# A change to a kernel

A Trainium2 kernel in Tile for eight cores. Each change is traced through the code before it is run; then its result is given, and at the end why.

## The inputs

From the reference program:

~~~python
kernel_name = 'mk_flamingo_gated_d1_seqx_r8_868bf6'
~~~

The reference program's inputs, by name, type and shape, before any split over the cores:

~~~text
x: bfloat16 [4, 256, 256]
ctx_512: bfloat16 [4, 256, 64]
g_xattn: bfloat16 [1]
g_ffn: bfloat16 [1]
L0_xattn_W_k: bfloat16 [64, 64]
L0_xattn_b_k: bfloat16 [64]
L0_xattn_ln_gamma: bfloat16 [256]
L0_xattn_ln_beta: bfloat16 [256]
L0_ffn_router_w: bfloat16 [256, 8]
L0_ffn_w1: bfloat16 [8, 256, 1024]
L0_ffn_w2: bfloat16 [8, 512, 256]
L0_ffn_w_gate: bfloat16 [256, 1024]
L0_ffn_w_up: bfloat16 [256, 1024]
L0_ffn_w_down: bfloat16 [1024, 256]
~~~

## The kernel

This version passes the check below.

~~~python
import concourse.bass as bass
import concourse.tile as tile
from concourse import mybir
from concourse.libnrt import PhysicalAddress, get_dma_mask_from_physical, logical_to_physical_core_id
BF = mybir.dt.bfloat16
F32 = mybir.dt.float32
I32 = mybir.dt.int32
ACT = mybir.ActivationFunctionType
ALU = mybir.AluOpType
AX = mybir.AxisListType
ENG = mybir.EngineType
C = 96
def input_shard_spec():
    batch = ("core_a", "core_b")
    return {
        "x": (batch, None, None),
        "ctx_512": (batch, None, None),
        "L0_ffn_w1": ("hbm", None, None),
        "L0_ffn_w2": ("hbm", None, None),
        "L0_ffn_w_gate": (None, "hbm"),
        "L0_ffn_w_up": (None, "hbm"),
        "L0_ffn_w_down": ("hbm", None),
    }
def kernel(tc, ins, outs):
    nc = tc.nc
    out = outs[0]
    with (
        tc.sbuf_pool(name="cst", bufs=1) as cst,
        tc.sbuf_pool(name="wk", bufs=2) as wk,
        tc.psum_pool(name="ps", bufs=1) as ps,
        tc.manual_schedule(engines={ENG.Activation, ENG.DVE, ENG.PE, ENG.Pool}),
    ):
        V, S, PE, GP = nc.vector, nc.scalar, nc.tensor, nc.gpsimd
        def sbt(name, shape, dt=F32):
            return cst.tile(shape, dt, name=name)
        def pst(tag, shape, dt=F32, bufs=2):
            return ps.tile(shape, dt, tag=tag, name="p" + tag, bufs=bufs)
        ctx_sb = sbt("ctx_sb", [128, 2, 65], BF)
        x_sb = sbt("x_sb", [128, 2, 256], BF)
        wa = sbt("wa", [64, 65], BF)
        gam = sbt("gam", [128, 256], BF)
        bet = sbt("bet", [128, 256], BF)
        rw = sbt("rw", [128, 2, 8], BF)
        gx = sbt("gx", [128, 1], BF)
        gf = sbt("gf", [128, 1], BF)
        wg = sbt("wg", [128, 2, 512], BF)
        wu = sbt("wu", [128, 2, 512], BF)
        wd = sbt("wd", [128, 4, 256], BF)
        w1 = [sbt(f"w1_{e}", [128, 2, 1024], BF) for e in range(4)]
        w2 = [sbt(f"w2_{e}", [128, 4, 256], BF) for e in range(4)]
        nc.sync.dma_start(out=ctx_sb[:, :, 0:64], in_=ins["ctx_512"][0].rearrange("(t p) d -> p t d", p=128))
        nc.sync.dma_start(out=x_sb[:], in_=ins["x"][0].rearrange("(t p) d -> p t d", p=128))
        nc.sync.dma_start(out=wa[:, 0:64], in_=ins["L0_xattn_W_k"][:, :])
        nc.sync.dma_start(out=gam[:], in_=ins["L0_xattn_ln_gamma"][:].unsqueeze(0).to_broadcast([128, 256]))
        nc.sync.dma_start(out=gx[:], in_=ins["g_xattn"][:].unsqueeze(0).to_broadcast([128, 1]))
        nc.sync.dma_start(out=bet[:], in_=ins["L0_xattn_ln_beta"][:].unsqueeze(0).to_broadcast([128, 256]))
        nc.sync.dma_start(out=gf[:], in_=ins["g_ffn"][:].unsqueeze(0).to_broadcast([128, 1]))
        nc.sync.dma_start(out=wg[:], in_=ins["L0_ffn_w_gate"].rearrange("(k p) f -> p k f", p=128))
        nc.sync.dma_start(out=wu[:], in_=ins["L0_ffn_w_up"].rearrange("(k p) f -> p k f", p=128))
        for e in range(4):
            nc.sync.dma_start(out=w1[e][:], in_=ins["L0_ffn_w1"][e].rearrange("(k p) f -> p k f", p=128))
            nc.sync.dma_start(out=w2[e][:], in_=ins["L0_ffn_w2"][e].rearrange("(k p) f -> p k f", p=128))
            if e == 0:
                nc.sync.dma_start(out=wd[:], in_=ins["L0_ffn_w_down"].rearrange("(k p) f -> p k f", p=128))
        cm = sbt("cm", [128, 2, 256], BF)
        idb = sbt("idb", [128, 128], BF)
        idh = sbt("idh", [128, 128], BF)
        tri = sbt("tri", [128, 128], BF)
        ones = sbt("ones", [128, 512], BF)
        one = ones[:, 0:128]
        iot = sbt("iot", [128, C], BF)
        e5 = sbt("e5", [128, 1])
        S.preload_act_table_set("natural_log_exp_and_others")
        V.memset(idb[:], 0.0)
        V.memset(cm[:, 0, 128:256], -1.0 / 256)
        V.memset(cm[:, 1, 0:128], -1.0 / 256)
        GP.affine_select(out=idb[:], in_=idb[:], pattern=[[-1, 128]], base=0, channel_multiplier=1, compare_op=ALU.not_equal, fill=1.0)
        for k in range(2):
            V.tensor_scalar(cm[:, k, k * 128:k * 128 + 128], idb[:], -1.0 / 256, None, ALU.add)
        V.memset(ones[:], 1.0)
        V.memset(e5[:], 1e-5)
        V.tensor_scalar(idh[:], idb[:], 0.5, None, ALU.mult)
        V.memset(ctx_sb[:, :, 64:65], 1.0)
        GP.dma_start(out=wa[:, 64:65], in_=ins["L0_xattn_b_k"][:].unsqueeze(1))
        par = GP.partition_id() % 2
        GP.dma_start(out=rw[:, :, 0:4], in_=ins["L0_ffn_router_w"][:, bass.ds(par * 4, 4)].rearrange("(k p) e -> p k e", p=128))
        GP.dma_start(out=rw[:, :, 4:8], in_=ins["L0_ffn_router_w"][:, bass.ds(4 - par * 4, 4)].rearrange("(k p) e -> p k e", p=128))
        GP.affine_select(out=tri[:], in_=one, pattern=[[1, 128]], base=0, channel_multiplier=-1, compare_op=ALU.is_gt, fill=0.0)
        GP.iota(iot[:], pattern=[[1, C]], base=0, channel_multiplier=0, allow_small_or_imprecise_dtypes=True)
        def pair(name, w, dt=F32):
            return sbt(name, [128, 2, w], dt)
        s6, mv, cx, nm1, xc = pair("s6", 6), pair("mv", 2), pair("cx", 1), pair("nm1", 1), pair("xc", 256)
        sq, v, lv, q = pair("sq", 256, BF), pair("v", 1), pair("lv", 1), pair("q", 1)
        L, nm, ex, sm = pair("L", 256), pair("nm", 1), pair("ex", 256, BF), pair("sm", 1)
        rs, rt, x1c, lx = pair("rs", 1), pair("rt", 1), pair("x1c", 256, BF), pair("lx", 8)
        hn = [sbt(f"hn{t}", [128, 256], BF) for t in range(2)]
        v2, lv2, r2 = pair("v2", 1), pair("lv2", 1), pair("r2", 1)
        drt, dr2, eT = pair("drt", 128, BF), pair("dr2", 128, BF), [sbt(f"eT{t}", [128, 2, 128], BF) for t in range(2)]
        l, m8, mk, mb, pm = pair("l", 8), pair("m8", 8), pair("mk", 4, BF), pair("mb", 4), pair("pm", 4, BF)
        av, dl, th, mh, g2 = pair("av", 1), pair("dl", 4), pair("th", 4), pair("mh", 4), pair("g2", 4, BF)
        hT = sbt("hT", [128, 2, 256], BF)
        xT = sbt("xT", [128, 2, 256], BF)
        cT = sbt("cT", [65, 256], BF)
        cc_sb = sbt("cc_sb", [128, 2, 65], BF)
        G = sbt("G", [65, 65], BF)
        M1 = sbt("M1", [65, 256], BF)
        Mg = sbt("Mg", [65, 256], BF)
        uT = [sbt(f"uT{t}", [65, 128], BF) for t in range(2)]
        cs = sbt("cs", [128, 8])
        eg, eg1, er, tgx, tgf = (sbt(n, [128, 1]) for n in ("eg", "eg1", "er", "tgx", "tgf"))
        ci = sbt("ci", [1, 1], I32)
        cf = sbt("cf", [1, 1])
        part = [sbt(f"part{t}", [128, 256], BF) for t in range(2)]
        every = sbt("every", [128, 8, 512], BF)
        o_sb = sbt("o_sb", [128, 4, 512], BF)
        plg = pst("lg", [128, 64], bufs=1)
        op = ps.tile([128, 2, 256], F32, name="op")
        def warm(n, w=512):
            for _ in range(n):
                PE.matmul(dmy[:, 0:w], lhsT=one, rhs=ones[:, 0:w], start=True, stop=True, skip_group_check=True)
        pcc = pst("u", [128, 2, 65])
        for j in range(2):
            for k in range(2):
                PE.matmul(pcc[:, j, :], lhsT=cm[:, k, j * 128:j * 128 + 128], rhs=ctx_sb[:, k, :], start=(k == 0), stop=(k == 1))
        S.copy(cc_sb[:], pcc[:])
        pcT = pst("g", [65, 256])
        for k in range(2):
            PE.matmul(pcT[:], lhsT=ctx_sb[:, k, :], rhs=cm[:, k, :], start=(k == 0), stop=(k == 1))
        V.bn_stats(s6[:, 0, :], x_sb[:, 0, :])
        V.tensor_copy(cT[:], pcT[:])
        px = [pst("s", [128, 2, 128], BF) for t in range(2)]
        for k in range(2):
            PE.transpose(px[0][:, k, :], x_sb[:, 0, k * 128:k * 128 + 128], idb[:])
        S.copy(xT[:, :, 0:128], px[0][:])
        pG = pst("g", [65, 65])
        PE.matmul(pG[:], lhsT=wa[:], rhs=wa[:], start=True, stop=True)
        V.tensor_copy(G[:], pG[:])
        for k in range(2):
            PE.transpose(px[1][:, k, :], x_sb[:, 1, k * 128:k * 128 + 128], idb[:])
        V.tensor_copy(xT[:, :, 128:256], px[1][:])
        pM = pst("g", [65, 256])
        PE.matmul(pM[:], lhsT=G[:], rhs=cT[:], start=True, stop=True)
        S.copy(M1[:], pM[:])
        V.bn_stats(s6[:, 1, :], x_sb[:, 1, :])
        for t in range(2):
            p = pst("u", [65, 128])
            for k in range(2):
                PE.matmul(p[:], lhsT=cc_sb[:, k, :], rhs=xT[:, k, t * 128:t * 128 + 128], start=(k == 0), stop=(k == 1))
            V.tensor_copy(uT[t][:], p[:])
        V.tensor_tensor(Mg[:], pM[:], gam[0:65, :], ALU.mult)
        S.activation(eg[:], gx[:], ACT.Exp, scale=2.0)
        sM = [pst("s", [128, 256]) for t in range(2)]
        for t in range(2):
            PE.matmul(sM[t][:], lhsT=uT[t][:], rhs=M1[:], start=True, stop=True)
        sG = pst("g", [128, 2, 256])
        for t in range(2):
            PE.matmul(sG[:, t, :], lhsT=uT[t][:], rhs=Mg[:], start=True, stop=True)
        dmy = pst("u", [128, 512])
        for t in range(2):
            V.bn_aggr(mv[:, t, :], s6[:, t, :])
        V.tensor_scalar(cx[:], mv[:, :, 1:2], 1e-5, 256e-6, ALU.add, ALU.mult)
        V.tensor_scalar(eg1[:], eg[:], 1.0, None, ALU.add)
        V.reciprocal(er[:], eg1[:])
        V.tensor_scalar(tgx[:], er[:], -2.0, 1.0, ALU.mult, ALU.add)
        V.scalar_tensor_tensor(nm1[:], tgx[:].unsqueeze(1).to_broadcast([128, 2, 1]), -1.0 / 256, mv[:, :, 0:1], ALU.mult, ALU.subtract)
        for t in range(2):
            GP.tensor_scalar(xc[:, t, :], x_sb[:, t, :], nm1[:, t, :], 1.0, ALU.add, ALU.mult)
        for t in range(2):
            S.activation(sq[:, t, :], sM[t][:], ACT.Square, accum_out=v[:, t, :])
            S.activation(lv[:, t, :], v[:, t, :], ACT.Ln, scale=1.0 / 256, bias=cx[:, t, :])
            S.activation(q[:, t, :], lv[:, t, :], ACT.Exp, scale=-0.5)
        for t in range(2):
            PE.matmul(op[:, t, :], lhsT=idh[:], rhs=x_sb[:, t, :], start=(t == 0), stop=False, skip_group_check=True)
        warm(3)
        for k in range(2):
            PE.matmul(plg[:, 0:8], lhsT=one, rhs=rw[:, k, :], start=(k == 0), stop=(k == 1))
        for t in range(2):
            for k in range(2):
                PE.matmul(plg[:, 8 + 8 * t:16 + 8 * t], lhsT=xT[:, k, t * 128:t * 128 + 128], rhs=rw[:, k, :], start=(k == 0), stop=(k == 1))
        for t in range(2):
            V.scalar_tensor_tensor(L[:, t, :], sG[:, t, :], q[:, t, :], bet[:], ALU.mult, ALU.add)
            V.tensor_reduce(nm[:, t, :], L[:, t, :], axis=AX.X, op=ALU.max, negate=True)
            S.activation(ex[:, t, :], L[:, t, :], ACT.Exp, bias=nm[:, t, :], accum_out=sm[:, t, :])
        warm(1, 256)
        peT = [pst("g", [128, 2, 128], BF) for t in range(2)]
        for t in range(2):
            for k in range(2):
                PE.transpose(peT[t][:, k, :], ex[:, t, k * 128:k * 128 + 128], idb[:])
            warm(1)
        V.reciprocal(rs[:, 0, :], sm[:, 0, :])
        V.tensor_copy(cs[:], plg[:, 0:8])
        V.tensor_tensor(rt[:, 0, :], tgx[:], rs[:, 0, :], ALU.mult)
        V.scalar_tensor_tensor(lx[:, 0, :], cs[:], nm1[:, 0, :], plg[:, 8:16], ALU.mult, ALU.add)
        V.scalar_tensor_tensor(x1c[:, 0, :], ex[:, 0, :], rt[:, 0, :], xc[:, 0, :], ALU.mult, ALU.add)
        S.copy(eT[0][:], peT[0][:])
        V.reciprocal(rs[:, 1, :], sm[:, 1, :])
        V.scalar_tensor_tensor(lx[:, 1, :], cs[:], nm1[:, 1, :], plg[:, 16:24], ALU.mult, ALU.add)
        V.tensor_tensor(rt[:, 1, :], tgx[:], rs[:, 1, :], ALU.mult)
        V.tensor_copy(eT[1][:], peT[1][:])
        V.scalar_tensor_tensor(x1c[:, 1, :], ex[:, 1, :], rt[:, 1, :], xc[:, 1, :], ALU.mult, ALU.add)
        for t in range(2):
            GP.tensor_scalar(drt[:, t, :], idh[:], 0.0, rt[:, t, :], ALU.add, ALU.mult)
        for t in range(2):
            S.activation(sq[:, t, :], x1c[:, t, :], ACT.Square, accum_out=v2[:, t, :])
            S.activation(lv2[:, t, :], v2[:, t, :], ACT.Ln, scale=1.0 / 256, bias=e5[:])
            S.activation(r2[:, t, :], lv2[:, t, :], ACT.Exp, scale=-0.5)
        for t in range(2):
            GP.tensor_scalar(hn[t][:], x1c[:, t, :], 0.0, r2[:, t, :], ALU.add, ALU.mult)
        for t in range(2):
            for k in range(2):
                PE.matmul(plg[:, 24 + 8 * t:32 + 8 * t], lhsT=eT[t][:, k, :], rhs=rw[:, k, :], start=(k == 0), stop=(k == 1))
        for t in range(2):
            V.scalar_tensor_tensor(l[:, t, :], plg[:, 24 + 8 * t:32 + 8 * t], rt[:, t, :], lx[:, t, :], ALU.mult, ALU.add)
        V.tensor_scalar(dr2[:, 0, :], idb[:], r2[:, 0, :], None, ALU.mult)
        for t in range(2):
            V.max(m8[:, t, :], l[:, t, :])
            PE.matmul(op[:, t, :], lhsT=drt[:, t, :], rhs=ex[:, t, :], start=False, stop=False, skip_group_check=True)
        V.tensor_tensor(mk[:], l[:, :, 0:4], m8[:, :, 1:2].to_broadcast([128, 2, 4]), ALU.is_ge)
        V.tensor_scalar(mb[:], mk[:], -512.0, 512.0, ALU.mult, ALU.add)
        warm(1)
        def h_T(t):
            ph = pst("g", [128, 2, 128])
            for k in range(2):
                PE.matmul(ph[:, k, :], lhsT=x1c[:, t, k * 128:k * 128 + 128], rhs=dr2[:, t, :], start=True, stop=True)
            (S.copy if t == 0 else V.tensor_copy)(hT[:, :, t * 128:t * 128 + 128], ph[:])
        h_T(0)
        warm(1)
        S.preload_act_table_set("silu_and_others")
        pos = plg[:, 40:48].rearrange("p (t e) -> p t e", t=2)
        cnt = plg[:, 48:52]
        PE.matmul(pos[:, 0, :], lhsT=tri[:], rhs=mk[:, 0, :], start=True, stop=True)
        PE.matmul(pos[:, 1, :], lhsT=one, rhs=mk[:, 0, :], start=True, stop=False)
        PE.matmul(pos[:, 1, :], lhsT=tri[:], rhs=mk[:, 1, :], start=False, stop=True)
        V.tensor_tensor(pm[:], mb[:], pos, ALU.add)
        V.tensor_scalar(dr2[:, 1, :], idb[:], r2[:, 1, :], None, ALU.mult)
        sel = [sbt(f"sel{t}", [128, 4, C], BF) for t in range(2)]
        selg = [sbt(f"selg{t}", [128, 4, C], BF) for t in range(2)]
        hs = sbt("hs", [128, 2, 4 * C], BF)
        st = [sbt(f"st{t}", [C, 4, 128], BF) for t in range(2)]
        bc = [128, 4, C]
        def select(eng, t, io):
            return eng.tensor_tensor(sel[t][:], io[:].unsqueeze(1).to_broadcast(bc), pm[:, t, :].unsqueeze(2).to_broadcast(bc), ALU.is_equal)
        def weigh(eng, t):
            return eng.tensor_tensor(selg[t][:], sel[t][:], g2[:, t, :].unsqueeze(2).to_broadcast(bc), ALU.mult)
        h_T(1)
        select(V, 0, iot)
        select(V, 1, iot)
        PE.matmul(cnt, lhsT=one, rhs=mk[:, 0, :], start=True, stop=False)
        PE.matmul(cnt, lhsT=one, rhs=mk[:, 1, :], start=False, stop=True)
        def shared_up(c):
            pg = pst("g", [128, 2, 256])
            pu = pst("u", [128, 2, 256])
            for (pp, w) in ((pg, wg), (pu, wu)):
                for f in range(2):
                    cc = (c * 2 + f) * 128
                    for k in range(2):
                        PE.matmul(pp[:, f, :], lhsT=w[:, k, cc:cc + 128], rhs=hT[:, k, :], start=(k == 0), stop=(k == 1))
            sg = wk.tile([128, 2, 256], BF, name="sg")
            S.activation(sg[:], pg[:], ACT.Silu)
            return sg, pu
        def shared_mul(sg, pu):
            ac = wk.tile([128, 2, 256], BF, name="ac")
            V.scalar_tensor_tensor(ac[:], sg[:], tgf[:], pu[:], ALU.mult, ALU.mult)
            return ac
        def shared_down(c, ac, fs_=(0, 1)):
            for f in fs_:
                for t in range(2):
                    PE.matmul(op[:, t, :], lhsT=ac[:, f, t * 128:t * 128 + 128], rhs=wd[:, c * 2 + f, :], start=False, stop=False, skip_group_check=True)
        acs = []
        def expert_up(e, hs, pre=None):
            pg = pst("g", [128, 4, C])
            pu = pst("u", [128, 4, C])
            for (pp, o) in ((pg, 0), (pu, 512)):
                for f in range(4):
                    for k in range(2):
                        PE.matmul(pp[:, f, :], lhsT=w1[e][:, k, o + f * 128:o + f * 128 + 128], rhs=hs[:, k, e * C:e * C + C], start=(k == 0), stop=(k == 1))
            sg = wk.tile([128, 4, C], BF, name="esg")
            S.activation(sg[:], pg[:], ACT.Silu)
            if pre:
                acs.append(pre())
            ac = wk.tile([128, 4, C], BF, name="eac")
            V.tensor_tensor(ac[:], sg[:], pu[:], ALU.mult)
            return ac
        def expert_down(e, ac):
            p = pst("s", [C, 256])
            for f in range(4):
                PE.matmul(p[:], lhsT=ac[:, f, :], rhs=w2[e][:, f, :], start=(f == 0), stop=(f == 3))
            y = wk.tile([C, 256], BF, name="y")
            (S.copy if e % 2 == 1 else V.tensor_copy)(y[:], p[:])
            return y
        def scatter(e, y):
            for t in range(2):
                PE.matmul(op[:, t, :], lhsT=st[t][:, e, :], rhs=y[:], start=False, stop=(e == 3), skip_group_check=True)
        sg0, pu0 = shared_up(0)
        S.activation(tgf[:], gf[:], ACT.Tanh)
        V.tensor_reduce(cf[:], cnt[0:1, :], axis=AX.X, op=ALU.max)
        V.tensor_tensor(av[:], m8[:, :, 0:1], m8[:, :, 1:2], ALU.add)
        V.scalar_tensor_tensor(dl[:], av[:].to_broadcast([128, 2, 4]), -0.5, l[:, :, 0:4], ALU.mult, ALU.add)
        V.tensor_copy(ci[:], cf[:])
        for t in range(2):
            S.activation(th[:, t, :], dl[:, t, :], ACT.Tanh, scale=r2[:, t, :])
        pgt = [pst("s", [128, 4 * C]) for k in range(2)]
        for k in range(2):
            for t in range(2):
                PE.matmul(pgt[k][:], lhsT=hn[t][:, k * 128:k * 128 + 128], rhs=sel[t][:].rearrange("p e c -> p (e c)"), start=(t == 0), stop=(t == 1))
        V.tensor_scalar(mh[:], mk[:], 0.5, tgf[:], ALU.mult, ALU.mult)
        V.scalar_tensor_tensor(g2[:], th[:], 1.0, mh[:], ALU.add, ALU.mult)
        for t in range(2):
            weigh(GP, t)
        S.copy(hs[:, 0, :], pgt[0][:])
        V.tensor_copy(hs[:, 1, :], pgt[1][:])
        ac0 = shared_mul(sg0, pu0)
        sg1, pu1 = shared_up(1)
        a = [None] * 4
        y = [None] * 4
        a[0] = expert_up(0, hs, pre=lambda: shared_mul(sg1, pu1))
        ac1 = acs[0]
        shared_down(0, ac0)
        a[1] = expert_up(1, hs)
        y[0] = expert_down(0, a[0])
        pst_ = pst("s", [C, 8, 128], BF)
        for t in range(2):
            for e in range(4):
                PE.transpose(pst_[:, 4 * t + e, :], selg[t][:, e, :], idb[:])
        S.copy(st[0][:], pst_[:, 0:4, :])
        V.tensor_copy(st[1][:], pst_[:, 4:8, :])
        a[2] = expert_up(2, hs)
        y[1] = expert_down(1, a[1])
        scatter(0, y[0])
        a[3] = expert_up(3, hs)
        y[2] = expert_down(2, a[2])
        scatter(1, y[1])
        shared_down(1, ac1, (0,))
        y[3] = expert_down(3, a[3])
        shared_down(1, ac1, (1,))
        scatter(2, y[2])
        scatter(3, y[3])
        most = nc.values_load(ci[:], engines=(ENG.PE, ENG.Activation, ENG.DVE), min_val=0, max_val=256)
        fb = tc.alloc_semaphore("overflow")
        fg, fu, fs = pst("g", [128, 512]), pst("u", [128, 512]), pst("s", [128, 512])
        fsb = fs[:].bitcast(BF)
        io, hr = sbt("io", [128, C], BF), sbt("hr", [128, 2, 4 * C], BF)
        fsg, fac, fy = sbt("fsg", [128, 4, C], BF), sbt("fac", [128, 4, C], BF), sbt("fy", [C, 256], BF)
        with tc.If(most > C, preferred_fallthrough_block=False):
            finished = {}
            with tc.tile_critical(name="overflow", done=finished):
                n = 0
                def step(eng, *fns):
                    nonlocal n
                    eng.wait_ge(fb, n)
                    for f in fns:
                        i = f()
                    i.then_inc(fb, 1)
                    n += 1
                for r in range(1, -(-256 // C)):
                    step(V, lambda: V.tensor_scalar(io[:], iot[:], float(r * C), None, ALU.add))
                    step(V, *[lambda t=t: select(V, t, io) for t in range(2)])
                    step(V, *[lambda t=t: weigh(V, t) for t in range(2)])
                    for k in range(2):
                        step(PE, *[lambda t=t: PE.matmul(fs[:, 0:4 * C], lhsT=hn[t][:, k * 128:k * 128 + 128], rhs=sel[t][:].rearrange("p e c -> p (e c)"), start=(t == 0), stop=(t == 1)) for t in range(2)])
                        step(V, lambda: V.tensor_copy(hr[:, k, :], fs[:, 0:4 * C]))
                    for t in range(2):
                        step(PE, *[lambda e=e: PE.transpose(fsb[0:C, e * 128:e * 128 + 128], selg[t][:, e, :], idb[:]) for e in range(4)])
                        step(V, lambda: V.tensor_copy(st[t][:].rearrange("p e c -> p (e c)"), fsb[0:C, 0:512]))
                    for e in range(4):
                        step(PE, *[lambda pp=pp, o=o, f=f, k=k: PE.matmul(pp[:, f * C:f * C + C], lhsT=w1[e][:, k, o + f * 128:o + f * 128 + 128], rhs=hr[:, k, e * C:e * C + C], start=(k == 0), stop=(k == 1)) for (pp, o) in ((fg, 0), (fu, 512)) for f in range(4) for k in range(2)])
                        step(S, lambda: S.activation(fsg[:].rearrange("p f c -> p (f c)"), fg[:, 0:4 * C], ACT.Silu))
                        step(V, lambda: V.tensor_tensor(fac[:].rearrange("p f c -> p (f c)"), fsg[:].rearrange("p f c -> p (f c)"), fu[:, 0:4 * C], ALU.mult))
                        step(PE, *[lambda f=f: PE.matmul(fs[0:C, 0:256], lhsT=fac[:, f, :], rhs=w2[e][:, f, :], start=(f == 0), stop=(f == 3)) for f in range(4)])
                        step(V, lambda: V.tensor_copy(fy[:], fs[0:C, 0:256]))
                        step(PE, *[lambda t=t: PE.matmul(op[:, t, :], lhsT=st[t][:, e, :], rhs=fy[:], start=False, stop=False, skip_group_check=True) for t in range(2)])
                finished[(fb, n)] = [io, hr, fsg, fac, fy, fg, fu, fs, op, *sel, *selg, *st, iot, pm, g2, *hn, idb, *w1, *w2]
        S.copy(part[0][:], op[:, 0, :])
        S.copy(part[1][:], op[:, 1, :])
        with tc.collective(replica_groups=[list(range(8))], shared_outs=[every[:]], sems=4) as cc:
            for arm in tc.SwitchCoreId([ENG.Pool, ENG.DVE, ENG.SP], n=256):
                base = arm.logical - arm.logical % 8
                r = arm.logical % 8
                dst = logical_to_physical_core_id(base, arm.node_id_4)
                def lane(q, t):
                    return cc.sems[0 if q == 1 else 1 if q < 4 else 2 + t]
                if r != 0:
                    pa = PhysicalAddress.from_phys(dst, node_id=arm.node_id_4)
                    for t in range(2):
                        cc.remote_dma(every[:, r, t * 256:t * 256 + 256], part[t][:], remote_sem=lane(r, t), pid=pa.pnc, routing_id=arm.pa.rid,
                                      dma_engine_mask=get_dma_mask_from_physical(int(arm) % 128, dst))
                else:
                    def total(qs, n):
                        return n * sum(bin(get_dma_mask_from_physical(logical_to_physical_core_id(base + q, arm.node_id_4), dst)).count("1") for q in qs)
                    cc.wait_entry_barrier(synchronizes=[every[:]])
                    cc.wait_inc(cc.sems[0], total([1], 2), acquire=[every[:, 1, :]])
                    for t in range(2):
                        V.tensor_tensor(o_sb[:, 0, t * 256:t * 256 + 256], part[t][:], every[:, 1, t * 256:t * 256 + 256], ALU.add)
                    nc.sync.dma_start(out=out[0].rearrange("(t p) d -> p t d", p=128), in_=o_sb[:, 0, :].rearrange("p (t d) -> p t d", t=2))
                    cc.wait_inc(cc.sems[1], total([2, 3], 2), acquire=[every[:, 2:4, :]])
                    V.tensor_tensor(o_sb[:, 1, :], every[:, 2, :], every[:, 3, :], ALU.add)
                    nc.sync.dma_start(out=out[1].rearrange("(t p) d -> p t d", p=128), in_=o_sb[:, 1, :].rearrange("p (t d) -> p t d", t=2))
                    for t in range(2):
                        c0, c1 = t * 256, t * 256 + 256
                        cc.wait_inc(cc.sems[2 + t], total([4, 5, 6, 7], 1), acquire=[every[:, 4:8, c0:c1]])
                        V.tensor_tensor(o_sb[:, 2:4, c0:c1], every[:, 4:8:2, c0:c1], every[:, 5:8:2, c0:c1], ALU.add)
                        nc.sync.dma_start(out=out[2:4, t * 128:t * 128 + 128, :].rearrange("b p d -> p b d"), in_=o_sb[:, 2:4, c0:c1])
~~~

## The check

Each version is built for the chip and then run in the instruction-level simulator with its race detector on. The run must end, and the outputs must be finite and agree with the reference within bounds. A version can fail by a data race, a semaphore race, a deadlock, NaN or inf, wrong values, a read of memory that it has not written, or a refusal by the build. The simulator fills memory that was never written with NaN and refuses most reads of bytes that still belong to an earlier tile. Tile gives a tile its slot at its first write; tiles of one tag take their slots in the order in which the code first writes them, while other ready work may be reordered; a deadlock over slots is found when the kernel is built. The race detector takes semaphore waits and drains, with what follows from them, as order. Queue order serves between TensorE's matmuls and transposes, except in the row-tile case below; on another engine it does not order a compute instruction's write after an earlier compute instruction's read, whatever the distance. It also counts as data races, when nothing orders them, two engines on one PSUM bank and 32-partition quadrant, reads included; two matmuls from different row tiles of one tiling mode into one bank and quadrant; and two Pool instructions in which different Q7 cores both read or both write the same 16 partitions, the cores being counted from each operand's start partition. A wait on an engine's compute instruction covers its earlier compute instructions. Most reads of SBUF or PSUM bytes last written under another tensor's name are refused, padding included.

## Change 1, to the kernel above

~~~diff
--- before.py
+++ after.py
@@ -111,8 +111,8 @@
         ci = sbt("ci", [1, 1], I32)
         cf = sbt("cf", [1, 1])
         part = [sbt(f"part{t}", [128, 256], BF) for t in range(2)]
-        every = sbt("every", [128, 8, 512], BF)
-        o_sb = sbt("o_sb", [128, 4, 512], BF)
+        every = sbt("every", [128, 4, 512], BF)
+        o_sb = sbt("o_sb", [128, 1, 512], BF)
         plg = pst("lg", [128, 64], bufs=1)
         op = ps.tile([128, 2, 256], F32, name="op")
         def warm(n, w=512):
@@ -372,31 +372,41 @@
                 finished[(fb, n)] = [io, hr, fsg, fac, fy, fg, fu, fs, op, *sel, *selg, *st, iot, pm, g2, *hn, idb, *w1, *w2]
         S.copy(part[0][:], op[:, 0, :])
         S.copy(part[1][:], op[:, 1, :])
-        with tc.collective(replica_groups=[list(range(8))], shared_outs=[every[:]], sems=4) as cc:
+        with tc.collective(replica_groups=[list(range(8))], shared_outs=[every[:]], shared_ins=[p[:] for p in part], sems=4) as cc:
             for arm in tc.SwitchCoreId([ENG.Pool, ENG.DVE, ENG.SP], n=256):
+                me = int(arm) % 128
                 base = arm.logical - arm.logical % 8
                 r = arm.logical % 8
-                dst = logical_to_physical_core_id(base, arm.node_id_4)
-                def lane(q, t):
-                    return cc.sems[0 if q == 1 else 1 if q < 4 else 2 + t]
-                if r != 0:
-                    pa = PhysicalAddress.from_phys(dst, node_id=arm.node_id_4)
-                    for t in range(2):
-                        cc.remote_dma(every[:, r, t * 256:t * 256 + 256], part[t][:], remote_sem=lane(r, t), pid=pa.pnc, routing_id=arm.pa.rid,
-                                      dma_engine_mask=get_dma_mask_from_physical(int(arm) % 128, dst))
+                def core(q):
+                    return logical_to_physical_core_id(base + q, arm.node_id_4)
+                def pnc(q):
+                    return PhysicalAddress.from_phys(core(q), node_id=arm.node_id_4).pnc
+                def engines(q, to):
+                    return bin(get_dma_mask_from_physical(core(q), core(to))).count("1")
+                if r == 0:
+                    cc.wait_entry_barrier(synchronizes=[every[:]])
+                    for t in range(2):
+                        c0, c1 = t * 256, t * 256 + 256
+                        cc.wait_inc(cc.sems[t], engines(1, 0) + engines(2, 0), acquire=[every[:, 0:2, c0:c1]])
+                        V.tensor_tensor(o_sb[:, 0, c0:c1], part[t][:], every[:, 0, c0:c1], ALU.add)
+                    nc.sync.dma_start(out=out[0].rearrange("(t p) d -> p t d", p=128), in_=o_sb[:, 0, :].rearrange("p (t d) -> p t d", t=2))
+                    nc.sync.dma_start(out=out[1].rearrange("(t p) d -> p t d", p=128), in_=every[:, 1, :].rearrange("p (t d) -> p t d", t=2))
+                    for t in range(2):
+                        c0, c1 = t * 256, t * 256 + 256
+                        cc.wait_inc(cc.sems[2 + t], engines(4, 0) + engines(6, 0), acquire=[every[:, 2:4, c0:c1]])
+                        nc.sync.dma_start(out=out[2:4, t * 128:t * 128 + 128, :].rearrange("b p d -> p b d"), in_=every[:, 2:4, c0:c1])
+                elif r == 1:
+                    for t in range(2):
+                        cc.remote_dma(every[:, 0, t * 256:t * 256 + 256], part[t][:], remote_sem=cc.sems[t], pid=pnc(0), routing_id=arm.pa.rid,
+                                      dma_engine_mask=get_dma_mask_from_physical(me, core(0)))
+                elif r % 2:
+                    for t in range(2):
+                        cc.remote_sem_update(cc.sems[t], pid=pnc(r - 1), routing_id=arm.pa.rid, release_for_reading=[part[t][:]],
+                                             dma_engine_mask=get_dma_mask_from_physical(me, core(r - 1)))
                 else:
-                    def total(qs, n):
-                        return n * sum(bin(get_dma_mask_from_physical(logical_to_physical_core_id(base + q, arm.node_id_4), dst)).count("1") for q in qs)
-                    cc.wait_entry_barrier(synchronizes=[every[:]])
-                    cc.wait_inc(cc.sems[0], total([1], 2), acquire=[every[:, 1, :]])
-                    for t in range(2):
-                        V.tensor_tensor(o_sb[:, 0, t * 256:t * 256 + 256], part[t][:], every[:, 1, t * 256:t * 256 + 256], ALU.add)
-                    nc.sync.dma_start(out=out[0].rearrange("(t p) d -> p t d", p=128), in_=o_sb[:, 0, :].rearrange("p (t d) -> p t d", t=2))
-                    cc.wait_inc(cc.sems[1], total([2, 3], 2), acquire=[every[:, 2:4, :]])
-                    V.tensor_tensor(o_sb[:, 1, :], every[:, 2, :], every[:, 3, :], ALU.add)
-                    nc.sync.dma_start(out=out[1].rearrange("(t p) d -> p t d", p=128), in_=o_sb[:, 1, :].rearrange("p (t d) -> p t d", t=2))
-                    for t in range(2):
-                        c0, c1 = t * 256, t * 256 + 256
-                        cc.wait_inc(cc.sems[2 + t], total([4, 5, 6, 7], 1), acquire=[every[:, 4:8, c0:c1]])
-                        V.tensor_tensor(o_sb[:, 2:4, c0:c1], every[:, 4:8:2, c0:c1], every[:, 5:8:2, c0:c1], ALU.add)
-                        nc.sync.dma_start(out=out[2:4, t * 128:t * 128 + 128, :].rearrange("b p d -> p b d"), in_=o_sb[:, 2:4, c0:c1])
+                    for t in range(2):
+                        cc.wait_inc(cc.sems[t], engines(r + 1, r), acquire=[part[t][:]], block_collective=True)
+                        cc.remote_dma_fused([bass.RemoteDMATransfer(
+                            srcs=[bass.Src(part[t][:]), bass.Src(part[t][:], pnc=pnc(r + 1))],
+                            dsts=[bass.Dst(every[:, r // 2, t * 256:t * 256 + 256], rid=arm.pa.rid, pnc=pnc(0), write_sem=cc.sems[(0 if r == 2 else 2) + t].sem)],
+                            dma_engine_mask=get_dma_mask_from_physical(me, core(0)), alu_op=bass.HOSTGEN_ALU_ADD)])
~~~

### Trace

1. The hunks, in order.
 - `every` goes from [128, 8, 512] to [128, 4, 512] BF, and `o_sb` from [128, 4, 512] to [128, 1, 512] BF. Both are in the SBUF pool `cst`, one tile per name.
 - The collective gains `shared_ins=[p[:] for p in part]`; `sems=4` stays.
 - `me`, `core`, `pnc` and `engines` replace `dst`, `lane`, `pa` and `total`.
 - The r == 0 arm keeps two DVE adds and drops the adds for out[1] to out[3]. Its output DMAs for those read `every`.
 - The r == 1 arm still sends `part`, now to slot 0, on sems[0] and sems[1].
 - Arms r = 3, 5, 7 only update semaphores on core r-1.
 - Arms r = 2, 4, 6 wait for that, then issue one fused DMA per t, with two sources and an add. No PSUM bank changes.

2. Space. `every` falls from 8192 to 4096 bytes per partition and `o_sb` from 4096 to 1024. The total shrinks by 7168 bytes, so space closes.

3. Slots of `every`. r = 1 writes `every[:, 0, ...]`. The fused DMA writes `every[:, r // 2, ...]`: r = 2 gives 1, r = 4 gives 2, r = 6 gives 3. Four writers have four different slots, each with t = 0 on columns 0:256 and t = 1 on 256:512. All 4 × 512 columns are written before use, and index 3 is the last of the shape. No two remote writes overlap and none is out of bounds.

4. Which sums reach which rows? `input_shard_spec` gives `"x": (batch, None, None)` over core_a and core_b; the old code paired 0+1, 2+3, 4+5 and 6+7. In the new code core 0 adds its `part[t]` to slot 0 from core 1, giving out[0]. Core 2 adds its own part and that of `pnc(r + 1)`, core 3, giving slot 1 and out[1]. Cores 4 and 6 do the same with 5 and 7, giving slots 2 and 3, which go to `out[2:4]`. The pairing is unchanged.

5. Shapes and dtypes of the output DMAs. `every[:, 1, :]` rearranged with t = 2 is [128, 2, 256], matching out[1] as p t d. `every[:, 2:4, c0:c1]` is [128, 2, 256], and `out[2:4, t*128:t*128+128, :]` as p b d is [128, 2, 256]. `every` is BF, as `o_sb` was, so these SP copies introduce no cast that was not already in the source dtype. `o_sb[:, 0, ...]` is the only index left on a middle extent of 1.

6. Semaphores on core 0, in numbers. Let m(q) be the number of engines in the mask from core q to core 0. sems[0] gets m(1) from core 1's t = 0 transfer and m(2) from core 2's, since `write_sem=cc.sems[(0 if r == 2 else 2) + t].sem` gives index 0. The wait is `engines(1, 0) + engines(2, 0)`, the whole sum. sems[1] is the same for t = 1. sems[2] gets m(4) and m(6) for t = 0, and sems[3] the same for t = 1, each awaited once in full.
 - Can the wait pass early through a mixture of arrivals? The target equals everything that can arrive on that semaphore, so it passes only when both transfers have finished. The Trainium skill's DMA page warns that an intermediate count of a shared semaphore does not say which data landed. Here only the full count is used.
 - The old factor was `total([1], 2)`: two transfers on one semaphore. Now each t has its own, so a factor of 1 is right.

7. Semaphores on cores 2, 4 and 6. On core 2, sems[t] is raised only by core 3, with mask `get_dma_mask_from_physical(me, core(r - 1))`, that is from core 3 to core 2. The wait is `engines(r + 1, r)`, with r = 2 also 3 to 2. The sender uses `me = int(arm) % 128` and the waiter `core(3)`; the old code paired the same two expressions for its senders and `total`, and both name the physical id of the sending core. Core 2's fused DMA increments core 0's sems[t], because its `Dst` names `pnc=pnc(0)`, not core 2's own semaphore. One producer and one wait exist on each.

8. Is the remote `part` written before it is read? On core 3, `S.copy(part[t][:], op[:, t, :])` writes it, and `release_for_reading=[part[t][:]]` ties the update to that write. Core 2 then waits with `acquire=[part[t][:]]` and `block_collective=True` before `remote_dma_fused`. Its local source is its own `part[t]`, written by its own S.copy, on which the acquire and the read of the same tile both depend. All cores build the same `cst` tiles, so the same address names core 3's part. Nothing overwrites `part` afterwards on any core, so a late remote read meets no later write printed here.

9. Does a remote write or update reach a core that is not ready? Core 0 keeps `cc.wait_entry_barrier(synchronizes=[every[:]])` before touching `every`. Cores 2, 4 and 6 do not call it, but no peer writes their `every`; a peer only increments their semaphores and reads a peer's released part. How `remote_sem_update` waits for the peer's readiness is inside the builder and not printed. The old senders likewise show no explicit wait of their own. This stays an open point rather than a finding.

10. Cycles. Odd cores send without waiting for data. Core 2 waits on 3, 4 on 5 and 6 on 7; core 0 waits on 1, 2, 4 and 6. No odd core waits on an even one for data, and core 0's data wait feeds no sender. The graph of data waits is acyclic. Within an even core, t = 0 waits for sems[0] and then sends, and t = 1 follows; core 3 issues both updates unconditionally, so blocking the collective queue at t = 0 does not hold back its own release.

11. Reads on core 0. DVE reads `part[t]` and `every[:, 0, c0:c1]` after the acquire over `every[:, 0:2, c0:c1]`. The out[1] DMA on SP reads all 512 columns of slot 1; both t waits stand before it and acquire the two halves. The SP loads of slots 2 and 3 follow the acquire of exactly `every[:, 2:4, c0:c1]`. SP is in the switch list `[ENG.Pool, ENG.DVE, ENG.SP]`, so it can take the wait. The DVE consumer that used to stand between the wait and the DMA is gone, but the read is of the acquired range itself. Each `o_sb` half is written once and sent once.

12. Is the fused add legal and close enough? The Trainium skill's DMA page lists the DMA engine's collective-compute unit as adding two streams elementwise, with a 2048-element limit; each row has 256 elements. Its sources and destination are SBUF, all BF, with no cast and no PSUM. The old DVE add also took two BF inputs and rounded to BF, so the values stay within the same rounding. The page's warning on an accumulating DMA concerns reading its own destination; this one reads two sources and writes a separate slot once. The page ties accumulation to software descriptors in the ordinary path; the printed form is `HOSTGEN_ALU_ADD`, whose builder check is not printed.

13. Weighing. Slots, counts, pairing and waits agree, and no certain fault was found. The riskiest access is the even core's read of the odd core's `part[t]`; `cc.wait_inc(cc.sems[t], engines(r + 1, r), acquire=[part[t][:]], block_collective=True)` with the sender's `release_for_reading` closes it. The remaining risk is an unseen readiness rule or builder refusal around the fused transfer. The forecast is a pass.

Verdict before the run: it passes the check (chance of passing: 75 in 100).

### Result

The version failed with a data race.

~~~text
concourse.bass_interp.WorkerRaceCondition: Worker process crashed during simulation: 4 (exit code 1), 6 (exit code 1), 8 (exit code 1)
Worker 4 raised bass_rust.RaceCondition: The program ends on core 3 while core 2's remote DMA may still be reading part0_222 there: the source has no read_sem, and no engine of core 3 is ordered after the read. Give the source a read_sem and wait for it on core 3, or have core 3 wait for a signal or handshake that core 2 issues after its wait on the transfer's local_sem.
Instruction I-932 :  PL RemoteDMAHostgenTriggerAnt wait:S[monotonic_255]>=R[Pool_monotonic_255_cnt] out=[dt.bfloat16@every_224_set+512:[[2048, 128], [1, 256]]] in=[dt.bfloat16@part0_222_set:[[256, 128], [1, 256]], dt.bfloat16@part0_222_set:[[256, 128], [1, 256]]] local_sem_update=SyncUpdate(sync_type='semaphore', id=130, ant_name='DMAHOSTGEN1_88', update_mode='sem-add-imm', update_value=16, update_reg=None) dma_engine_masks=[65535] alu_ops=[1] n_srcs=[2] n_dsts=[1] dst_core_ids=[4] dst_routing_ids=[0] dst_write_sems=[102] dst_write_sem_names=['collective_0_88'] src_core_ids=[256, 7] src_read_s [cut]
Traceback:
File "kernel.py", line 409, in kernel
cc.remote_dma_fused([bass.RemoteDMATransfer(
(The other workers' errors are in this exception's `raised`, and on stderr.)
~~~

## Trying a fix

The message says that core 2's remote DMA may still be reading core 3's `part0` when core 3's program ends. On core 3 the arm `elif r % 2:` issues two `remote_sem_update` calls and then expects nothing. Core 2 waits for them and reads through `bass.Src(part[t][:], pnc=pnc(r + 1))`, which signals core 0 through `write_sem` but has no signal for core 3. Step 8 of the trace looked only for a later write; the end of the owner's program needs the same order. The fused line set this off, for both t and for the pairs 4/5 and 6/7. A repair must tell each odd core that its source was read and make it expect that count. Its `cc.sems[t]` receive nothing else from a peer, so they can carry it. The message is cut at the source read fields.

~~~diff
--- before.py
+++ after.py
@@ -404,9 +404,10 @@
                         cc.remote_sem_update(cc.sems[t], pid=pnc(r - 1), routing_id=arm.pa.rid, release_for_reading=[part[t][:]],
                                              dma_engine_mask=get_dma_mask_from_physical(me, core(r - 1)))
+                        cc.wait_inc(cc.sems[t], engines(r - 1, 0), acquire_for_writing=[part[t][:]])
                 else:
                     for t in range(2):
                         cc.wait_inc(cc.sems[t], engines(r + 1, r), acquire=[part[t][:]], block_collective=True)
                         cc.remote_dma_fused([bass.RemoteDMATransfer(
-                            srcs=[bass.Src(part[t][:]), bass.Src(part[t][:], pnc=pnc(r + 1))],
+                            srcs=[bass.Src(part[t][:]), bass.Src(part[t][:], pnc=pnc(r + 1), read_sem=cc.sems[t].sem)],
                             dsts=[bass.Dst(every[:, r // 2, t * 256:t * 256 + 256], rid=arm.pa.rid, pnc=pnc(0), write_sem=cc.sems[(0 if r == 2 else 2) + t].sem)],
                             dma_engine_mask=get_dma_mask_from_physical(me, core(0)), alu_op=bass.HOSTGEN_ALU_ADD)])
~~~

Each fused read now raises `sems[t]` on the odd core, and the announced count is waited for before that core's program ends. The wait does not block the collective, so the second update is not held and no cycle appears. The count uses the mask from the even core to core 0, as the transfer does. The risks are a different increment per engine for reads and the exact form of `read_sem`; both likely follow the write side. Chance of passing: 72 in 100.

The patched version passed the check.

The run confirms that `read_sem` is accepted on a source and that the announced count is reached. It was not run on a chip. The added wait and the added `read_sem` ran together, so neither is proven alone. The patch cures the fault: odd cores now wait for the end of each read. The wait does not hold the collective, so the second update of an odd core is not placed behind the read for t = 0; the end of that core's program is. The t loop and the odd arm cover all three pairs.

## Why change 1 failed

The rule comes from the message: a core's program may not end while another core's DMA may still read its buffer, unless an engine there is ordered after that read. The end of a Tile kernel waits for every count that its core has announced, so an announced count for the read gives that order. In the kernel before the change each sending core pushed its own `part`, and no remote core read it.

On a chip, harm would need something to rewrite core 3's SBUF after its program ends; the printed code does not show whether anything does. Not run.

The trace in hindsight. Step 8 stopped short: "Nothing overwrites `part` afterwards on any core, so a late remote read meets no later write printed here." The sentence holds, but the step took it for safety and never asked what core 3 waits for before its program ends. Step 10's "Odd cores send without waiting for data" came close to the fact and used it only against a cycle. Step 13 named the right access as riskiest, then wrongly held it closed by the release and acquire, which order the read after core 3's write but order nothing after the read. The patched version adds that missing order.

Step 2's total is correct: 4096 + 3072 = 7168 bytes.

To carry over. When another core's DMA reads a core's buffer, check that the owner is ordered after the end of the read, by a `read_sem` or by a signal sent after the reader's own wait, before it rewrites the buffer or ends; a release and acquire before the read do not give that.
